# A change to a kernel

A Trainium2 kernel in raw Bass. Each change is traced through the code before it is run; then its result is given, and at the end why.

## The inputs

The reference program's inputs, by name, type and shape:

~~~text
L0_attn_x: float32 [16, 256, 128]
L0_attn_A_log: float32 [128, 16]
L0_attn_D_param: float32 [128]
L0_attn_W_bc: float32 [128, 32]
L0_attn_W_dt: float32 [128, 64]
L0_attn_W_dtproj: float32 [64, 128]
L0_attn_b_dtproj: float32 [128]
L0_ffn_gate_w: float32 [8, 128]
L0_ffn_w1: float32 [8, 128, 512]
L0_ffn_b1: float32 [8, 512]
L0_ffn_w2: float32 [8, 512, 128]
L0_ffn_b2: float32 [8, 128]
L1_attn_W_Q: float32 [128, 128]
L1_attn_W_K: float32 [128, 128]
L1_attn_W_V: float32 [128, 128]
L1_ffn_gamma: float32 [128]
L1_ffn_beta: float32 [128]
L1_ffn_Wg: float32 [8, 128]
L1_ffn_bg: float32 [8]
L1_ffn_W1: float32 [8, 512, 128]
L1_ffn_b1: float32 [8, 512]
L1_ffn_W2: float32 [8, 128, 512]
L1_ffn_b2: float32 [8, 128]
~~~

## The kernel

This version passes the check below. Parts that the changes do not touch are left out, as marked.

~~~python
from contextlib import ExitStack
import concourse.bass as bass
from concourse import mybir
ALU = mybir.AluOpType
ACT = mybir.ActivationFunctionType
AX_X = mybir.AxisListType.X
F32, F16, BF16 = mybir.dt.float32, mybir.dt.float16, mybir.dt.bfloat16
I32, U32 = mybir.dt.int32, mybir.dt.uint32
P = 128
SEQ, SLEN, D = 16, 256, 128
NTOK = SEQ * SLEN
TILES = NTOK // P
GROUPS = 8
TG = TILES // GROUPS
GC = TG * P
NS = 16
RANK = 64
NE = 8
HID = 512
HC = HID // P
HEADS, HD = 16, 8
LN_EPS = 1e-5
TOP_EPS = (1e-9, 1e-8)
BLOCKS = 72
TICKS = ((0, 7, 10, 11, 11, 11, 11, 11), (9,) * GROUPS)
LATE = 6
WINDOW = 4
CR = 4
PR = 4
SUMLAG = 3
FETCHED = 3
BPG = 9
QKV = 2
EXPS = 7
DRAIN = 7
BACK = 4
FR = 3
DOWN = 4
XIN = 4
XR = 8
RR = 4
AHEAD = 4
PAIRS = 2 * TILES
CHUNK = 8
CHUNKS = PAIRS // CHUNK
POOL_HIGH = (1, 4, 6)
assert BLOCKS >= 2 * TILES + NE - 1 and all(sum(t) == BLOCKS for t in TICKS) and BLOCKS % XR == 0 and XR % 2 == 0 and BLOCKS % RR == 0
CLOSE = sum(TICKS[0][:-1]) + NS
class Steps:
    def __init__(self, eng, sem):
        self.eng, self.sem, self.n = eng, sem, 0
    def done(self, ins):
        ins.then_inc(self.sem, 1)
        self.n += 1
    def wait(self):
        self.eng.wait_ge(self.sem, self.n)
    def seq(self, ins):
        self.done(ins)
        self.wait()
def build(nc, a, out):
    ctx = ExitStack()
    with ctx:
        def sb(name, shape, dt=F32):
            return ctx.enter_context(nc.sbuf_tensor(name, shape, dt))
        def ps(name, shape, dt=F32):
            return ctx.enter_context(nc.psum_tensor(name, shape, dt))
        def sem(name):
            return ctx.enter_context(nc.semaphore(name))
        def dram(name, shape, dt):
            return nc.dram_tensor(name, shape, dt, kind="Internal").ap()
        rows_dram = [dram(f"rows{l}", [NTOK, 2 * D], F16) for l in range(2)]
        NRES = 2 * NTOK
# ... lines 73 to 75 left out
        xT = sb("xT", [P, NTOK])
        big = sb("big", [P, NTOK])
# ... lines 78 to 86 left out
        b1_parts = sb("b1_parts", [P, P], F16)
        chosen = sb("chosen", [P, 2 * NE * HC], F16)
        rows = sb("rows", [P, 2, TG, 2 * D], F16)
# ... lines 90 to 93 left out
        b1 = sb("b1", [P, 2 * 2 * NE * HC])
        idf = sb("idf", [P, P])
# ... lines 96 to 98 left out
        ones = sb("ones", [P, P], BF16)
        pick = sb("pick", [96, 2 * NS], BF16)
        wbc = sb("wbc", [P, P])
        wdt = sb("wdt", [P, RANK])
        wdp = sb("wdp", [RANK, D])
        gate = sb("gate", [P, 2, NE])
        wqkv = sb("wqkv", [P, 3 * D])
        gb = sb("gb", [P, 2, D])
        cols = sb("cols", [P, 2 + NS])
        avec = sb("avec", [P, NS])
        bgate = sb("bgate", [P, NE])
        stats = sb("stats", [P, TILES, 6])
        mean = sb("mean", [P, TILES])
        vare = sb("vare", [P, TILES])
        rstd = sb("rstd", [P, TILES])
        ntmp = sb("ntmp", [P, TILES])
        logits = sb("logits", [P, TILES, NE])
# ... lines 116 to 119 left out
        topw = sb("topw", [P, 2, TILES])
# ... lines 121 to 123 left out
        pb = ps("pb", [P, 4, GC])
        ph = ps("ph", [P, 2, HID])
        px = ps("px", [P, 2 * GC], F16)
        po = ps("po", [P, GC])
# ... lines 128 to 130 left out
        s_b1T, s_b1h, s_b1p, s_b2p = sem("s_b1T"), sem("s_b1h"), sem("s_b1p"), sem("s_b2p")
# ... lines 132 to 139 left out
        s_back = [sem(f"s_back{i}") for i in range(BACK)]
        s_out = sem("s_out")
        s_pool = sem("s_pool")
        s_act = sem("s_act")
        s_dve = sem("s_dve")
        s_const = sem("s_const")
        s_aexp = sem("s_aexp")
        s_avec = sem("s_avec")
        s_whi, s_wlo = sem("s_whi"), sem("s_wlo")
        s_var, s_rstd = sem("s_var"), sem("s_rstd")
        s_xn = sem("s_xn")
        s_xnT = sem("s_xnT")
        s_xT = sem("s_xT")
        s_lg = sem("s_lg")
        s_bc, s_parts = sem("s_bc"), sem("s_parts")
        s_low, s_lowout = sem("s_low"), sem("s_lowout")
# ... lines 156 to 161 left out
        s_topw = sem("s_topw")
# ... lines 163 to 172 left out
        s_yT, s_yTT = sem("s_yT"), sem("s_yTT")
        s_att = sem("s_att")
        s_xr, s_xrout = sem("s_xr"), sem("s_xrout")
        s_l1, s_gelu = sem("s_l1"), sem("s_gelu")
        s_l2, s_res = sem("s_l2"), sem("s_res")
        s_x1 = sem("s_x1")
        s_add = sem("s_add")
        s_norm = sem("s_norm")
        s_xf, s_gb = sem("s_xf"), sem("s_gb")
        s_qkv, s_v = sem("s_qkv"), sem("s_v")
        s_qks, s_qke = sem("s_qks"), sem("s_qke")
        s_tran = sem("s_tran")
        block = ctx.enter_context(nc.Block())
# ... lines 186 to 190 left out
        var2, rstd2, tmp2 = (stats[:, :, :].rearrange("p t c -> p (t c)")[:, i * TILES:(i + 1) * TILES] for i in range(3))
# ... lines 192 to 197 left out
        tmp_a, tmp_b = (arena[:, 2 * HID + k * GC:2 * HID + (k + 1) * GC] for k in range(2))
# ... lines 199 to 202 left out
        x_all = x[:, :, :].rearrange("p t c -> p (t c)")
        xf = big[:, :].rearrange("p (t c) -> p t c", t=TILES)
        logits_all = logits[:, :, :].rearrange("p t k -> p (t k)")
        low = res[:, :, :].rearrange("p r c -> p (r c)")[0:RANK, 0:GC]
        product = decay_all.rearrange("p (k t c) -> p k t c", k=2, t=TG)
        py = pb[:, 3, :]
        c_stage = xrow[:, :, :].rearrange("p r c -> p (r c)").bitcast(F32).rearrange("p (k c) -> p k c", k=2)
        SMALL = 20
        def group(g):
            return bass.ds(g * GC, GC)
        def tile(g, t):
            return bass.ds(g * GC + t * P, P)
        def col(i):
            return bass.ds(i, 1)
        def ticks_of(l, g):
            return range(sum(TICKS[l][:g]), sum(TICKS[l][:g + 1]))
        def inverted_at(c):
            return 3 + 2 * c
        def po_of(l, b):
            return pb[:, 3, 0:D] if l == 1 and b % 2 else po[:, 0:D]
        def turned(par):
            return ph[:, 0, :] if par else py
        def xfT(par):
            return tmp_b if par else tmp_a
        def logs(g):
            return tmp_b if g % 2 else tmp_a
        def results(l, i):
            return big[:, i * GC:(i + 1) * GC] if l else decay[:, i, :]
        def highs(e, c):
            for i in range(CHUNK):
                q = c * CHUNK + i
                ins = e.tensor_scalar(high_one[:, c % 2, i, :], count_h[:, 0:BLOCKS], at_f[:, 1, q:q + 1],
                                      float(P * (q + 1)), ALU.is_equal, ALU.mult)
            return ins
        def block_at(tick, lag):
            b = tick - lag
            return b if 0 <= b < BLOCKS else None
        def c_row(at):
            return c_ring[:, at % CR - 2, :] if at % CR >= 2 else work[:, at % CR, :]
        def product_row(at):
            return work[:, 2 + at % PR, :]
        def tick_at(g, n):
            if g == GROUPS - 1:
                return CLOSE - NS + n
            first = LATE if g == 1 else 0
            here = ticks_of(0, g)
            for i, tick in enumerate(here):
                if n == first + (2 * i + 1) * (NS - first) // (2 * len(here)):
                    return tick
            return None
        def experts_of(e):
            values = {}
            def of(b):
                if b not in values:
                    values[b] = e.value_load(eid[0:1, col(b)], min_val=0, max_val=NE - 1)
                return values[b]
            return of
        @block.sync
        def _(e):
# ... lines 262 to 269 left out
                      (cols[:, 1:2], a["D_param"]), (cols[:, 2:2 + NS], a["A_log"]),
                                            (bgate[:, :], a["bg"].to_broadcast([P, NE]))]
            small += [(b1[:, (2 * k + l) * NE * HC:(2 * k + l + 1) * NE * HC], a[f"b1_{l}"])
                      for k in range(2) for l in range(2)]
            small += [(b2_raw[64 * k + l * NE:64 * k + (l + 1) * NE, :], a[f"b2_{l}"].rearrange("o (n d) -> (o n) d", n=NE))
                      for k in range(2) for l in range(2)]
            assert len(small) == SMALL
            for dst, src in small:
                e.dma_start(dst, src).then_inc(s_small, 16)
            def experts(i):
                l, n = i // NE, i % NE
                if i >= 8:
                    e.wait_ge(s_wlo, i - 7)
                e.dma_start(stage[:, i % 8, 0:HID], a[f"w1_{l}"][n]).then_inc(s_stage[i % 8], 16)
            for i in range(8):
                experts(i)
            def second(l):
                for n in range(0, NE, 2):
                    at = (l * NE + n) * HID
                    e.dma_start(w2f[:, at:at + 2 * HID].rearrange("p (n h) -> p n h", n=2),
                                a[f"w2_{l}"][n:n + 2].rearrange("n p h -> p n h")).then_inc(s_w2, 16)
            second(0)
            for dst, src in ((wqkv[:, :], a["wqkv"]), (gb[:, 0, :], a["gamma"].to_broadcast([P, D])),
                             (gb[:, 1, :], a["beta"].to_broadcast([P, D]))):
                e.dma_start(dst, src).then_inc(s_late, 16)
            for l in range(2):
                for g in range(GROUPS):
# ... lines 297 to 299 left out
                    if l == 0:
                        e.wait_ge(s_cT, g + 1)
                        e.dma_start(c_dram[:, group(g)], c_stage[112:128, g % 2, :]).then_inc(s_cst[g % 2], 16)
                        experts(8 + g)
                for k in range(2):
                    e.wait_ge(s_rout[k], 16 * (GROUPS // 2) * (l + 1))
                if l == 0:
                    second(1)
                    for k in range(2):
                        e.wait_ge(s_cst[k], 16 * GROUPS // 2)
                    e.wait_ge(s_topw, 1)
                    for g in range(GROUPS):
                        for n in range(NS):
# ... lines 313 to 360 left out
            def rows_low(l, g):
                e.wait_ge(s_rhi, l * GROUPS + g + 1)
                hi, lo = (rows[:, g % 2, :, k * D:(k + 1) * D] for k in range(2))
                e.tensor_tensor(lo, (xf if l else xn)[:, g * TG:(g + 1) * TG, :], hi, ALU.subtract).then_inc(s_rlo, 1)
# ... lines 365 to 385 left out
                def indices_in(l):
                    for k in range(2):
                        e.wait_ge(s_rout[k], 16 * (GROUPS // 2) * (l + 1))
                    e.wait_ge(s_idx, l + 1)
                def fetch(b):
                    at = l * BLOCKS + b
                    if at >= XR:
                        e.wait_ge(s_xr, (at - XR) // 2 + 1)
                    e.indirect_dma_start(xrow[:, b % XR, :], None, rows_dram[l],
                                         bass.IndirectOffsetOnAxis(row_of[:, b:b + 1], 0)).then_inc(s_row[b % XR], 16)
                def send(b):
                    e.wait_ge(s_res, l * BLOCKS + b + 1)
                    e.indirect_dma_start(res_dram[l], bass.IndirectOffsetOnAxis(pair_of[:, b:b + 1], 0),
                                         res[:, b % RR, :], None, bounds_check=NRES - 1,
                                         oob_is_err=False).then_inc(s_sent[b % RR], 16)
                def blocks_tick(tick):
                    if tick + AHEAD < BLOCKS:
                        fetch(tick + AHEAD)
                    if (b := block_at(tick, DOWN + 2)) is not None:
                        send(b)
                def weigh(at):
                    e.wait_ge(s_c[at % CR], 16 * (at // CR + 1))
                    e.wait_ge(s_scan, at + 1 + NS)
                    e.tensor_tensor(product_row(at), product_row(at), c_row(at), ALU.mult).then_inc(s_prod, 1)
# ... lines 410 to 423 left out
        @block.scalar
        def _(e):
            st = Steps(e, s_act)
            e.sem_inc(s_v, 1)
            e.wait_ge(s_small, 16 * SMALL)
            e.activation(avec[:, :], cols[:, 2:2 + NS], ACT.Exp).then_inc(s_aexp, 1)
            def rstd_of(n):
                e.wait_ge(s_var, n)
                st.seq(e.activation(ntmp[:, :], vare[:, :], ACT.Ln))
                e.activation(rstd[:, :], ntmp[:, :], ACT.Exp, scale=-0.5).then_inc(s_rstd, 1)
            def gate_exp(n):
                e.wait_ge(s_expin, n)
                e.activation(logits_all, logits_all, ACT.Exp).then_inc(s_expout, 1)
            rstd_of(1)
            def channels_out(g):
                e.wait_ge(s_xnT, g + 1)
                e.copy(xT[:, group(g)], py).then_inc(s_xT, 1)
            def low_out(g):
                e.wait_ge(s_low, g + 1)
                if g > 0:
                    e.wait_ge(s_pre, g)
                e.copy(low, pb[0:RANK, 2, :]).then_inc(s_lowout, 1)
            def c_out(g):
                e.wait_ge(s_bc, g + 1)
                if g >= 2:
                    e.wait_ge(s_cst[g % 2], 16 * (g // 2))
                e.copy(c_stage[96:128, g % 2, :], pb[96:128, 1, :]).then_inc(s_cT, 1)
            def softplus(g):
                e.wait_ge(s_pre, g + 1)
                if g >= 2:
                    e.wait_ge(s_delta, g)
                e.activation(logs(g), ph[:, 0, :], ACT.Abs, bias=cols[:, 0:1]).then_inc(s_abs, 1)
                if g % 2:
                    e.wait_ge(s_abs, g + 1)
                    for k in (g - 1, g):
                        st.done(e.activation(logs(k), logs(k), ACT.Exp, scale=-1.0))
                    st.wait()
                    for k in (g - 1, g):
                        e.activation(logs(k), logs(k), ACT.Ln, bias=1.0).then_inc(s_soft, 1)
            def weights_high(i):
                e.wait_ge(s_stage[i % 8], 32 if i >= NE else 16)
                sl = slice(i * HID, (i + 1) * HID)
                e.copy(w1h[:, sl], stage[:, i % 8, 0:HID]).then_inc(s_whi, 1)
            def rows_high(l, g):
                if l == 0:
                    e.wait_ge(s_xn, g + 1)
                else:
                    e.wait_ge(s_gb, g + 1)
                if g >= 2:
                    e.wait_ge(s_rout[g % 2], 16 * (g // 2 + l * GROUPS // 2))
                e.copy(rows[:, g % 2, :, 0:D], (xf if l else xn)[:, g * TG:(g + 1) * TG, :]).then_inc(s_rhi, 1)
# ... lines 475 to 487 left out
            def table_for(function):
                st.seq(e.activation(table[:, :], avec[0:1, 0:1], function))
            def decay_of(g, n):
                e.wait_ge(s_scan, g * NS + (n + 1))
                inner = [v.rearrange("p (s t) -> p s t", t=SLEN)[:, :, 1:SLEN] for v in (decay[:, n, :], big[:, group(g)])]
                e.activation(inner[0], inner[1], ACT.Exp, scale=avec[:, n:n + 1]).then_inc(s_a, 1)
            def block_in(l, b):
                pair = (l * BLOCKS + b) // 2
                e.wait_ge(s_xr, pair + 1)
                if pair >= 2:
                    e.wait_ge(s_l1, 2 * pair - 2)
                e.copy(xrT[:, pair % 2, :], px[:, 0:4 * D]).then_inc(s_xrout, 1)
            def block_gelu(l, b):
                at = l * BLOCKS + b
                e.wait_ge(s_l1, at + 1)
                if at >= FR:
                    e.wait_ge(s_l2, at - FR + 1)
                e.activation(hid_f[:, b % FR, :], ph[:, b % 2, :], ACT.Gelu).then_inc(s_gelu, 1)
            def block_out(l, b):
                at = l * BLOCKS + b
                e.wait_ge(s_l2, at + 1)
                e.wait_ge(s_sent[b % RR], 16 * (at // RR))
                e.copy(res[:, b % RR, :], po_of(l, b)).then_inc(s_res, 1)
            def blocks_tick(l, tick):
                if l == 1 and (b := block_at(tick, DOWN + 1)) is not None:
                    block_out(l, b)
                if (b := block_at(tick, 0)) is not None and b % 2 == 0:
                    block_in(l, b)
                if (b := block_at(tick, 2)) is not None:
                    block_gelu(l, b)
            def scan_group(g, due):
                for n in range(NS):
                    if (tick := tick_at(g, n)) is not None:
                        blocks_tick(0, tick)
                    if n % WINDOW == 0 and 0 < g * NS + n <= (GROUPS - 1) * NS:
                        due.extend(range(g * NS + n - WINDOW, g * NS + n))
                    if due and (tick is None or tick % 2 == 0):
                        for at in due:
                            decay_of(at // NS + 1, at % NS)
                        due.clear()
                        if g > 0:
                            table_for(ACT.Gelu)
                if g == GROUPS - 1:
                    for tick in range(CLOSE, BLOCKS + DRAIN):
                        blocks_tick(0, tick)
            e.wait_ge(s_wlo, 2 * NE)
            e.wait_ge(s_avec, 1)
            for n in range(NS):
                decay_of(0, n)
            due = []
            for g in range(GROUPS):
                scan_group(g, due)
            rstd_of(2)
            def normalise(g):
                for t in range(TG):
                    ins = e.activation(work_all[:, tile(g, t)], x_all[:, tile(g, t)], ACT.Identity,
                                       bias=ntmp[:, col(g * TG + t)], scale=rstd[:, col(g * TG + t)])
                ins.then_inc(s_xn, 1)
            e.wait_ge(s_norm, 1)
            normalise(0)
            normalise(1)
            e.wait_ge(s_var, 3)
            st.seq(e.activation(tmp2, var2, ACT.Ln))
            e.activation(rstd2, tmp2, ACT.Exp, scale=-0.5).then_inc(s_rstd, 1)
            for pair in range(0, GROUPS // 2 - 1):
                for par in range(2):
                    g = pair * 2 + par
                    e.wait_ge(s_xnT, g + (GROUPS + 1))
                    e.copy(xT[:, group(g)], turned(par)).then_inc(s_xT, 1)
                    normalise(g + 2)
            for g in range(GROUPS - 2, GROUPS):
                e.wait_ge(s_xnT, g + (GROUPS + 1))
                e.copy(xT[:, group(g)], turned(g % 2)).then_inc(s_xT, 1)
            for pair in range(0, GROUPS // 2):
                for par in range(2):
                    g = pair * 2 + par
                    rows_high(1, g)
                    e.wait_ge(s_xnT, g + (2 * GROUPS + 1))
                    e.wait_ge(s_lg, g + (GROUPS - 1))
                    e.copy(xfT(par), turned(par)).then_inc(s_xT, 1)
            gate_exp(2)
            def v_out(g):
                e.wait_ge(s_qkv, g + 2)
                if g >= 2:
                    e.wait_ge(s_tran, g)
                e.copy(v_of[g % 2].rearrange("p (t c h) -> p t c h", t=TG, c=HD),
                       pb[:, 2, :].rearrange("p (t h c) -> p t c h", t=TG, c=HD)).then_inc(s_v, 1)
            def head_exps(g):
                for k, at in enumerate((q_of[g % 2], work[:, 1, :])):
                    e.wait_ge(s_qks, g * 2 + (k + 2))
                    e.activation(at, at, ACT.Exp).then_inc(s_qke, 1)
            def head_group(g):
                for i, tick in enumerate(ticks_of(1, g)):
                    blocks_tick(1, tick)
                    if g + 1 < GROUPS:
                        if i == QKV + 1:
                            v_out(g + 1)
                        if i == EXPS:
                            head_exps(g + 1)
            e.wait_ge(s_topw, 2)
            v_out(0)
            head_exps(0)
            for g in range(GROUPS):
                head_group(g)
            for tick in range(BLOCKS, BLOCKS + DRAIN):
                blocks_tick(1, tick)
            for g in range(0, GROUPS):
                e.wait_ge(s_x1, g + (GROUPS + BACK + 1))
                e.dma_start(out[bass.ds(g * GC, GC), :].rearrange("(t p) d -> p t d", p=P),
                            x[:, bass.ds(g * TG, TG), :]).then_inc(s_out, 16)
            e.wait_ge(s_out, 16 * GROUPS)
        @block.tensor
        def _(e):
            e.sem_inc(s_qkv, 1)
            e.wait_ge(s_const, 1)
            e.wait_ge(s_small, 16 * SMALL)
            def to_channels(src, g, dst=py):
                for t in range(TG):
                    ins = e.transpose(dst[:, t * P:(t + 1) * P], src[:, tile(g, t)], idf[:, :])
                ins.then_inc(s_xnT, 1)
            def gate_logits(l, g, src):
                for t in range(TG):
                    at = (g * TG + t) * NE
                    ins = e.matmul(po[:, at:at + NE], src[:, tile(g, t)] if l == 0 else
                                   src[:, t * P:(t + 1) * P], gate[:, l, :], start=True, stop=True)
                ins.then_inc(s_lg, 1)
            def ranks(l):
                e.wait_ge(s_mask, l + 1)
                e.matmul(pb[:, 0, 0:TILES * NE], upper[:, :], mask[:, :], start=True, stop=True)
                e.matmul(pb[:, 1, 0:TILES * NE], ones[:, :], mask[:, :], start=True, stop=True).then_inc(s_rank, 1)
            e.transpose(pb[:, 0, 0:P], b1[:, :], idf[:, :]).then_inc(s_b1T, 1)
            e.wait_ge(s_xn, 1)
            to_channels(work_all, 0)
            for g in range(GROUPS):
                e.wait_ge(s_xT, g + 1)
                if g > 0:
                    e.wait_ge(s_lowout, g)
                e.matmul(pb[0:RANK, 2, :], wdt[:, :], xT[:, group(g)], start=True, stop=True).then_inc(s_low, 1)
                if g > 0:
                    e.wait_ge(s_parts, g)
                    e.wait_ge(s_cT, g)
                e.matmul(pb[:, 1, :], wbc[:, :], xT[:, group(g)], start=True, stop=True).then_inc(s_bc, 1)
                gate_logits(0, g, xT)
                if g + 1 < GROUPS:
# ... lines 632 to 634 left out
                if g > 0:
                    e.wait_ge(s_relu, g)
                e.matmul(ph[:, 0, :], wdp[:, :], low, start=True, stop=True).then_inc(s_pre, 1)
            ranks(0)
            e.wait_ge(s_slot, 1)
            def spread(g, n, bank, ready, c):
                e.matmul(pb[:, bank, :], pick[:, c + n:c + n + 1].to_broadcast([96, P]), parts[0:96, group(g)],
                         start=True, stop=True).then_inc(ready, 1)
            def b_row(g, n):
                at = g * NS + n
                if at >= 3:
                    e.wait_ge(s_scan, NS + at - 2)
                spread(g, n, at % 3, s_bb, 0)
            def y_sum(g, n):
                e.wait_ge(s_prod, g * NS + (n + 1))
                if n == 0:
                    e.wait_ge(s_att, g + 1)
                e.matmul(py, idf[:, :], product_row(g * NS + n), start=(n == 0), stop=(n == NS - 1))\
                    .then_inc(s_ysum, 1)
            def block_turn(l, b):
                at = l * BLOCKS + b
                for k in range(2):
                    e.wait_ge(s_row[(b + k) % XR], 16 * ((at + k) // XR + 1))
                if at >= 2:
                    e.wait_ge(s_xrout, at // 2)
                for k in range(4):
                    ins = e.transpose(px[:, k * D:(k + 1) * D], xrow[:, (b + k // 2) % XR, k % 2 * D:(k % 2 + 1) * D],
                                      idh[:, :])
                ins.then_inc(s_xr, 1)
# ... lines 664 to 693 left out
            def blocks_tick(l, tick, expert):
                if (b := block_at(tick, 0)) is not None and b % 2 == 0:
                    block_turn(l, b)
                if (b := block_at(tick, 2)) is not None:
                    block_up(l, b, expert)
                if (b := block_at(tick, DOWN)) is not None:
                    block_down(l, b, expert)
            def invert(l, c):
                e.wait_ge(s_low1, l * CHUNKS + c + 1)
                for i in range(CHUNK):
                    e.matmul(po[:, 0:BLOCKS], low_one[:, c % 2, i, :], high_one[:, c % 2, i, :],
                             start=(c == 0 and i == 0), stop=False)
                    ins = e.matmul(po[:, 0:BLOCKS], low_one[:, c % 2, i, :], high_row[:, c % 2, i, :],
                                   start=False, stop=(c == CHUNKS - 1 and i == CHUNK - 1))
                ins.then_inc(s_inv, 1)
            def to_tokens(g):
                e.wait_ge(s_yT, g + 1)
                for t in range(TG):
                    ins = e.transpose(py[:, t * P:(t + 1) * P], yT[:, t * P:(t + 1) * P], idf[:, :])
                ins.then_inc(s_yTT, 1)
            def scan_group(g, expert):
                for n in range(NS):
                    if n + 2 < NS:
                        b_row(g, n + 2)
                    elif g + 1 < GROUPS:
                        b_row(g + 1, n + 2 - NS)
                    for c in range(CHUNKS):
                        if inverted_at(c) == g * NS + n:
                            invert(0, c)
                    if n == LATE and g == 1:
                        e.wait_ge(s_b1p, 1)
                        e.wait_ge(s_b2p, 1)
                        e.wait_ge(s_w2, 8 * NE)
                    if n < SUMLAG and g > 0:
                        y_sum(g - 1, NS - SUMLAG + n)
                    if n == SUMLAG and g > 0:
                        to_tokens(g - 1)
                    if n == SUMLAG + 1:
                        y_sum(g, 0)
                    if n > SUMLAG:
                        y_sum(g, n - SUMLAG)
                    if (tick := tick_at(g, n)) is not None:
                        blocks_tick(0, tick, expert)
                if g == GROUPS - 1:
                    for n in range(NS - SUMLAG, NS):
                        y_sum(g, n)
                    for tick in range(CLOSE, BLOCKS + DRAIN):
                        blocks_tick(0, tick, expert)
                    to_tokens(g)
# ... lines 743 to 746 left out
                scan_group(g, expert)
            for g in range(GROUPS):
                e.wait_ge(s_xn, g + (GROUPS + 1))
                if g >= 2:
                    e.wait_ge(s_xT, g + (GROUPS - 1))
                to_channels(work_all, g, turned(g % 2))
            for g in range(GROUPS + 1):
                if g < GROUPS:
                    e.wait_ge(s_gb, g + 1)
                    e.wait_ge(s_xT, g + (2 * GROUPS - 1))
                    to_channels(big, g, turned(g % 2))
                if g > 0:
                    e.wait_ge(s_xT, g + 2 * GROUPS)
                    gate_logits(1, g - 1, xfT((g - 1) % 2))
            ranks(1)
            e.wait_ge(s_slot, 2)
            e.wait_ge(s_late, 48)
            def head_products(g):
                if g > 0:
                    e.wait_ge(s_qks, 2 * g + 1)
                    e.wait_ge(s_v, g + 1)
                for t in range(TG):
                    for k in range(3):
                        ins = e.matmul(pb[:, k, t * D:(t + 1) * D], xT[:, tile(g, t)], wqkv[:, k * D:(k + 1) * D],
                                       start=True, stop=True)
                ins.then_inc(s_qkv, 1)
            def head_group(g, expert):
                for i, tick in enumerate(ticks_of(1, g)):
                    blocks_tick(1, tick, expert)
                    if i == QKV and g + 1 < GROUPS:
                        head_products(g + 1)
# ... lines 778 to 788 left out
        def _(e):
# ... lines 790 to 792 left out
            for free in (s_delta, s_att, s_qks, s_tran):
                e.sem_inc(free, 1)
            def stats_of(src, g):
                for t in range(TG):
                    ins = e.bn_stats(stats[:, bass.ds(g * TG + t, 1), :].rearrange("p a c -> p (a c)"),
                                     src[:, tile(g, t)])
                return ins
            def moments(n):
# ... lines 801 to 803 left out
                st.seq(e.tensor_tensor(ntmp[:, :], ntmp[:, :], ntmp[:, :], ALU.mult))
                st.seq(e.tensor_tensor(vare[:, :], q_even, q_odd, ALU.add))
                e.tensor_scalar(mean[:, :], mean[:, :], 0.5, None, ALU.mult)
                st.seq(e.tensor_scalar(vare[:, :], vare[:, :], 1.0 / D, LN_EPS, ALU.mult, ALU.add))
                e.scalar_tensor_tensor(out=vare[:, :], in0=ntmp[:, :], scalar=0.25, in1=vare[:, :],
                                       op0=ALU.mult, op1=ALU.add).then_inc(s_var, 1)
                e.wait_ge(s_rstd, n)
                st.seq(e.tensor_tensor(ntmp[:, :], rstd[:, :], rstd[:, :], ALU.mult))
                st.seq(e.tensor_tensor(ntmp[:, :], ntmp[:, :], vare[:, :], ALU.mult))
                st.seq(e.tensor_scalar(ntmp[:, :], ntmp[:, :], -0.5, 1.5, ALU.mult, ALU.add))
                st.seq(e.tensor_tensor(rstd[:, :], rstd[:, :], ntmp[:, :], ALU.mult))
            def normalise(dst, src, g):
                for t in range(TG):
                    ins = e.tensor_scalar(dst[:, tile(g, t)], src[:, tile(g, t)],
                                          mean[:, col(g * TG + t)],
                                          rstd[:, col(g * TG + t)], ALU.subtract, ALU.mult)
                return ins
            def lows(l, c):
# ... lines 822 to 827 left out
                if l == 0 or c in POOL_HIGH:
                    e.wait_ge(s_high1, POOL_HIGH.index(c) + CHUNKS + 1 if l else c + 1)
                else:
                    st.seq(highs(e, c))
# ... lines 832 to 834 left out
            def rows_at(l):
                e.wait_ge(s_inv, (l + 1) * CHUNKS)
                v = po[:, 0:BLOCKS]
                st.seq(e.tensor_scalar(empty, v, 0.0, float(NRES + P), ALU.is_equal, ALU.mult))
                st.seq(e.scalar_tensor_tensor(out=pair_of[:, :], in0=v, scalar=float(-P), in1=empty,
                                              op0=ALU.add, op1=ALU.add))
                e.tensor_scalar(row_of[:, :], pair_of[:, :], NTOK - 1, None, ALU.bitwise_and).then_inc(s_idx, 1)
            def route(l):
                full, scratch = [P, TILES, NE], [0]
                def place(n):
                    scratch[0] += n
                    return work_all[:, scratch[0] - n:scratch[0]]
                def tk(v):
                    return v.rearrange("p (t k) -> p t k", t=TILES)
# ... lines 849 to 897 left out
                st.seq(e.tensor_reduce(hit[0:1, :], hits3, AX_X, ALU.add))
                e.tensor_scalar(eid[:, :], hit[0:1, :], float(NE - 1), None, ALU.min).then_inc(s_slot, 1)
                for c in range(CHUNKS if l else 0):
                    lows(l, c)
# ... lines 902 to 907 left out
                st.seq(e.tensor_scalar(sums, sums, 1.0, None, ALU.add))
                st.seq(e.reciprocal(topw[:, 0, :], sums))
                e.tensor_tensor(topw[:, 1, :], topw[:, 0, :], second_e, ALU.mult).then_inc(s_topw, 1)
                e.wait_ge(s_topw, l + 1)
            def combine(l, turn_, q):
                g = turn_ * BACK + q
                e.wait_ge(s_back[q], turn_ * 32 + (32 + l * (32 * GROUPS // BACK)))
                for k in range(2):
                    for t in range(TG):
                        at = x_all[:, tile(g, t)]
                        ins = e.scalar_tensor_tensor(out=at, in0=results(l, 2 * q + k)[:, t * D:(t + 1) * D],
                                                     scalar=topw[:, k, col(g * TG + t)], in1=at,
                                                     op0=ALU.mult, op1=ALU.add)
                    if k == 0:
                        st.seq(ins)
                ins.then_inc(s_x1, 1)
                e.wait_ge(s_x1, g + (BACK + 1 + l * GROUPS))
            for i in range(XIN):
                e.wait_ge(s_x[i], 16)
# ... lines 927 to 934 left out
            e.wait_ge(s_aexp, 1)
            e.tensor_scalar(avec[:, :], avec[:, :], -1.0, None, ALU.mult).then_inc(s_avec, 1)
            def scan_input(g):
                e.wait_ge(s_bc, g + 1)
                pg, left = parts[0:96, group(g)], hid[0:96, 0, :]
                st.seq(e.tensor_copy(pg, pb[0:96, 1, :]))
                e.tensor_tensor(left, pb[0:96, 1, :], pg, ALU.subtract).then_inc(s_parts, 1)
                e.wait_ge(s_parts, g + 1)
                e.tensor_copy(parts[32:64, group(g)], hid[32:64, 0, :])
                st.seq(e.tensor_copy(parts[64:96, group(g)], hid[64:96, 0, :]))
                st.seq(e.tensor_tensor(hid[64:96, 0, :], hid[64:96, 0, :], parts[64:96, group(g)], ALU.subtract))
                st.seq(e.tensor_copy(parts[64:96, group(g)], hid[64:96, 0, :]))
            def above_zero(g):
                e.wait_ge(s_abs, g + 1)
                e.tensor_scalar(big[:, group(g)], ph[:, 0, :], cols[:, 0:1], 0.0, ALU.add, ALU.max).then_inc(s_relu, 1)
            def soft(g, log):
                e.wait_ge(s_soft, g + 1)
                e.wait_ge(s_relu, g + 1)
                e.tensor_tensor(big[:, group(g)], big[:, group(g)], log, ALU.add).then_inc(s_delta, 1)
                st.seq(e.engine_nop())
            AHEAD = 2
            for g in range(AHEAD):
                normalise(work_all, x_all, g).then_inc(s_xn, 1)
            e.wait_ge(s_b1h, 1)
            e.tensor_tensor(b1_parts[64:128, :], pb[64:128, 0, 0:P], b1_parts[64:128, :], ALU.subtract).then_inc(s_b1p, 1)
            scan_input(0)
            above_zero(0)
            for pair in range(0, GROUPS // 2 - 1):
                g = pair * 2
                normalise(work_all, x_all, g + 2).then_inc(s_xn, 1)
                scan_input(g + 1)
                above_zero(g + 1)
                normalise(work_all, x_all, g + 3).then_inc(s_xn, 1)
                scan_input(g + 2)
                for k in range(2):
# ... lines 970 to 975 left out
            e.wait_ge(s_rlo, GROUPS)
            e.wait_ge(s_lg, GROUPS)
            st.seq(e.tensor_copy(logits_all, po[:, 0:TILES * NE]))
            route(0)
            def block_out(l, b):
                at = l * BLOCKS + b
                e.wait_ge(s_l2, at + 1)
                if at >= RR:
                    e.wait_ge(s_sent[b % RR], 16 * (at // RR))
                e.tensor_copy(res[:, b % RR, :], po[:, 0:D]).then_inc(s_res, 1)
            def blocks_tick(l, tick):
                if (b := block_at(tick, DOWN + 1)) is not None:
                    block_out(l, b)
            dx = work[:, 6, :]
            def drive(g, n):
                at = g * NS + n
                e.wait_ge(s_bb, at + 1)
                e.tensor_tensor(pb[:, at % 3, :], dx, pb[:, at % 3, :], ALU.mult).then_inc(s_bx, 1)
            def scan(g, n):
                at = g * NS + n
                e.wait_ge(s_a, at + 1)
                e.wait_ge(s_bx, at + 1)
                if at >= PR:
                    e.wait_ge(s_ysum, at - PR + 1)
                e.tensor_tensor_scan(product_row(at), decay[:, n, :], pb[:, at % 3, :],
                                     0.0, ALU.mult, ALU.add).then_inc(s_scan, 1)
            def weigh(g, n):
                at = g * NS + n
                e.wait_ge(s_c[at % CR], 16 * (at // CR + 1))
                e.wait_ge(s_scan, g * NS + (n + 1 + NS))
                e.tensor_tensor(product_row(at), product_row(at), c_row(at), ALU.mult).then_inc(s_prod, 1)
            def begin_scan(g):
                st.seq(e.tensor_tensor(dx, big[:, group(g)], xT[:, group(g)], ALU.mult))
                drive(g, 0)
            def skip_in(g):
                e.wait_ge(s_ysum, (g + 1) * NS)
                e.scalar_tensor_tensor(out=yT, in0=xT[:, group(g)], scalar=cols[:, 1:2], in1=py,
                                       op0=ALU.mult, op1=ALU.add).then_inc(s_yT, 1)
            def end_scan(g):
                e.wait_ge(s_yTT, g + 1)
                e.tensor_tensor(x_all[:, group(g)], x_all[:, group(g)], py, ALU.add).then_inc(s_att, 1)
            def scan_group(g):
                for n in range(NS):
                    if n + 1 < NS:
                        drive(g, n + 1)
                    if (tick := tick_at(g, n)) is not None:
                        blocks_tick(0, tick)
                    scan(g, n)
                    for c in range(CHUNKS):
                        if inverted_at(c) == g * NS + n + 1:
                            lows(0, c)
                    if inverted_at(CHUNKS) == g * NS + n + 1:
                        rows_at(0)
                    if n >= 1 and g == 0:
                        weigh(g, n - 1)
                    if n == SUMLAG - 1 and g > 0:
                        skip_in(g - 1)
                    if n == SUMLAG and g > 0:
                        end_scan(g - 1)
                if g == 0:
                    weigh(g, NS - 1)
                if g + 1 < GROUPS:
                    begin_scan(g + 1)
                if g == GROUPS - 1:
                    skip_in(g)
                    for tick in range(CLOSE, BLOCKS + DRAIN):
                        blocks_tick(0, tick)
                    end_scan(g)
# ... lines 1044 to 1052 left out
            moments(2)
            e.scalar_tensor_tensor(out=ntmp[:, :], in0=mean[:, :], scalar=-1.0, in1=rstd[:, :],
                                   op0=ALU.mult, op1=ALU.mult).then_inc(s_norm, 1)
            st.seq(e.tensor_tensor(tmp2, rstd[:, :], rstd[:, :], ALU.mult))
            st.seq(e.scalar_tensor_tensor(out=tmp2, in0=vare[:, :], scalar=-LN_EPS, in1=tmp2,
                                          op0=ALU.add, op1=ALU.mult))
            e.tensor_scalar(var2, tmp2, LN_EPS, None, ALU.add).then_inc(s_var, 1)
            e.wait_ge(s_rstd, 3)
            st.seq(e.tensor_tensor(tmp2, rstd2, rstd2, ALU.mult))
            st.seq(e.tensor_tensor(tmp2, tmp2, var2, ALU.mult))
            st.seq(e.tensor_scalar(tmp2, tmp2, -0.5, 1.5, ALU.mult, ALU.add))
            st.seq(e.tensor_tensor(rstd2, rstd2, tmp2, ALU.mult))
            e.wait_ge(s_late, 48)
            def scaled(g):
                e.wait_ge(s_xn, g + (GROUPS + 1))
                for t in range(TG):
                    at, i = tile(g, t), g * TG + t
                    ins = e.scalar_tensor_tensor(out=big[:, at], in0=work_all[:, at], scalar=rstd2[:, i:i + 1],
                                                 in1=gb[:, 0, :], op0=ALU.mult, op1=ALU.mult)
                ins.then_inc(s_xf, 1)
            def shifted(g):
                e.wait_ge(s_xf, g + 1)
                v = big[:, group(g)].rearrange("p (t c) -> p t c", t=TG)
                e.tensor_tensor(v, v, gb[:, 1, :].unsqueeze(1).to_broadcast([P, TG, D]), ALU.add).then_inc(s_gb, 1)
            for g in range(GROUPS):
                scaled(g)
                if g > 0:
                    shifted(g - 1)
            shifted(GROUPS - 1)
            e.wait_ge(s_lg, 2 * GROUPS)
            st.seq(e.tensor_tensor(logits[:, :, :], po[:, 0:TILES * NE].rearrange("p (t k) -> p t k", t=TILES),
                                   bgate[:, :].unsqueeze(1).to_broadcast([P, TILES, NE]), ALU.add))
            e.wait_ge(s_add, GROUPS)
            route(1)
            rows_at(1)
            k_, t_, o_ = (work[:, i, :] for i in (1, 3, 4))
            raw = t_[:, TG * HD * HD:2 * TG * HD * HD]
            qmax, kmax, qsum, ksum = (work[:, 5, i * 64:i * 64 + n] for i, n in enumerate((64, 32, 64, 32)))
            full = [P, HEADS, HD, HD]
            last = [P, HD, HD, HEADS]
            def head_shift(g):
                psq = pb[:, 0, :].rearrange("p (c d) -> p c d", d=HD)
                psk = pb[:, 1, :].rearrange("p (t h d) -> p t d h", t=TG, d=HD)
                e.wait_ge(s_qkv, g + 2)
                e.tensor_reduce(qmax, psq, AX_X, ALU.max)
                st.seq(e.tensor_reduce(kmax.rearrange("p (t d) -> p t d", t=TG), psk, AX_X, ALU.max))
                e.tensor_tensor(q_of[g % 2].rearrange("p (c d) -> p c d", d=HD), psq,
                                qmax.unsqueeze(2).to_broadcast([P, TG * HEADS, HD]), ALU.subtract).then_inc(s_qks, 1)
                e.tensor_tensor(k_.rearrange("p (t d h) -> p t d h", t=TG, d=HD), psk,
                                kmax.rearrange("p (t d) -> p t d", t=TG).unsqueeze(3).to_broadcast(
                                    [P, TG, HD, HEADS]), ALU.subtract).then_inc(s_qks, 1)
            def head_state(g):
                e.wait_ge(s_qke, g * 2 + 2)
# ... lines 1106 to 1147 left out
def kernel(**inputs):
# ... lines 1149 to 1153 left out
    def columns(b):
        return b.reshape(NE, HC, P).transpose(2, 0, 1).reshape(P, NE * HC)
# ... lines 1156 to 1170 left out
    aps = {k: nc.dram_tensor("in_" + k, w.shape, mybir.dt.from_np(w.dtype), kind="ExternalInput").ap()
           for k, w in arrays.items()}
    out = nc.dram_tensor("out", [NTOK, D], F32, kind="ExternalOutput").ap()
# ... lines 1174 to 1177 left out
~~~

## The check

Each version is built for the chip and then run in the instruction-level simulator with its race detector on. The run must end, and the outputs must be finite and agree with the reference within bounds. A version can fail by a data race, a semaphore race, a deadlock, NaN or inf, wrong values, a read of memory that it has not written, or a refusal by the build. The simulator fills memory that was never written with NaN and refuses most reads of bytes that still belong to an earlier tile.

## Change 1, to the kernel above

~~~diff
--- before.py
+++ after.py
@@ -102,6 +102,8 @@
         wdt = sb("wdt", [P, RANK])
         wdp = sb("wdp", [RANK, D])
         gate = sb("gate", [P, 2, NE])
+        gate1 = sb("gate1", [P, NE])
+        gbc = sb("gbc", [P, 2])
         wqkv = sb("wqkv", [P, 3 * D])
         gb = sb("gb", [P, 2, D])
         cols = sb("cols", [P, 2 + NS])
@@ -176,6 +178,7 @@
         s_l1, s_gelu = sem("s_l1"), sem("s_gelu")
         s_l2, s_res = sem("s_l2"), sem("s_res")
         s_x1 = sem("s_x1")
+        s_scl = sem("s_scl")
         s_add = sem("s_add")
         s_norm = sem("s_norm")
         s_xf, s_gb = sem("s_xf"), sem("s_gb")
@@ -207,7 +210,7 @@
         product = decay_all.rearrange("p (k t c) -> p k t c", k=2, t=TG)
         py = pb[:, 3, :]
         c_stage = xrow[:, :, :].rearrange("p r c -> p (r c)").bitcast(F32).rearrange("p (k c) -> p k c", k=2)
-        SMALL = 20
+        SMALL = 22
         def group(g):
             return bass.ds(g * GC, GC)
         def tile(g, t):
@@ -222,8 +225,6 @@
             return pb[:, 3, 0:D] if l == 1 and b % 2 else po[:, 0:D]
         def turned(par):
             return ph[:, 0, :] if par else py
-        def xfT(par):
-            return tmp_b if par else tmp_a
         def logs(g):
             return tmp_b if g % 2 else tmp_a
         def results(l, i):
@@ -273,6 +274,7 @@
                       for k in range(2) for l in range(2)]
             small += [(b2_raw[64 * k + l * NE:64 * k + (l + 1) * NE, :], a[f"b2_{l}"].rearrange("o (n d) -> (o n) d", n=NE))
                       for k in range(2) for l in range(2)]
+            small += [(gbc[:, 0:1], a["gamma"].rearrange("o d -> d o")), (gbc[:, 1:2], a["beta"].rearrange("o d -> d o"))]
             assert len(small) == SMALL
             for dst, src in small:
                 e.dma_start(dst, src).then_inc(s_small, 16)
@@ -429,8 +431,16 @@
             e.activation(avec[:, :], cols[:, 2:2 + NS], ACT.Exp).then_inc(s_aexp, 1)
             def rstd_of(n):
                 e.wait_ge(s_var, n)
-                st.seq(e.activation(ntmp[:, :], vare[:, :], ACT.Ln))
-                e.activation(rstd[:, :], ntmp[:, :], ACT.Exp, scale=-0.5).then_inc(s_rstd, 1)
+                e.activation(rstd[:, :], vare[:, :], ACT.Sqrt).then_inc(s_rstd, 1)
+            def weight(l, g):
+                q = g % BACK
+                e.wait_ge(s_topw, l + 1)
+                e.wait_ge(s_back[q], g // BACK * 32 + (32 + l * (32 * GROUPS // BACK)))
+                for k in range(2):
+                    for t in range(TG):
+                        at = results(l, 2 * q + k)[:, t * D:(t + 1) * D]
+                        ins = e.activation(at, at, ACT.Identity, scale=topw[:, k, col(g * TG + t)])
+                    ins.then_inc(s_scl, 1)
             def gate_exp(n):
                 e.wait_ge(s_expin, n)
                 e.activation(logits_all, logits_all, ACT.Exp).then_inc(s_expout, 1)
@@ -537,6 +547,8 @@
             due = []
             for g in range(GROUPS):
                 scan_group(g, due)
+            for g in range(GROUPS):
+                weight(0, g)
             rstd_of(2)
             def normalise(g):
                 for t in range(TG):
@@ -547,8 +559,7 @@
             normalise(0)
             normalise(1)
             e.wait_ge(s_var, 3)
-            st.seq(e.activation(tmp2, var2, ACT.Ln))
-            e.activation(rstd2, tmp2, ACT.Exp, scale=-0.5).then_inc(s_rstd, 1)
+            e.activation(rstd2, var2, ACT.Sqrt).then_inc(s_rstd, 1)
             for pair in range(0, GROUPS // 2 - 1):
                 for par in range(2):
                     g = pair * 2 + par
@@ -558,13 +569,8 @@
             for g in range(GROUPS - 2, GROUPS):
                 e.wait_ge(s_xnT, g + (GROUPS + 1))
                 e.copy(xT[:, group(g)], turned(g % 2)).then_inc(s_xT, 1)
-            for pair in range(0, GROUPS // 2):
-                for par in range(2):
-                    g = pair * 2 + par
-                    rows_high(1, g)
-                    e.wait_ge(s_xnT, g + (2 * GROUPS + 1))
-                    e.wait_ge(s_lg, g + (GROUPS - 1))
-                    e.copy(xfT(par), turned(par)).then_inc(s_xT, 1)
+            for g in range(GROUPS):
+                rows_high(1, g)
             gate_exp(2)
             def v_out(g):
                 e.wait_ge(s_qkv, g + 2)
@@ -591,10 +597,13 @@
                 head_group(g)
             for tick in range(BLOCKS, BLOCKS + DRAIN):
                 blocks_tick(1, tick)
-            for g in range(0, GROUPS):
-                e.wait_ge(s_x1, g + (GROUPS + BACK + 1))
-                e.dma_start(out[bass.ds(g * GC, GC), :].rearrange("(t p) d -> p t d", p=P),
-                            x[:, bass.ds(g * TG, TG), :]).then_inc(s_out, 16)
+            for g in range(GROUPS + 2):
+                if g < GROUPS:
+                    weight(1, g)
+                if g >= 2:
+                    e.wait_ge(s_x1, g - 2 + (GROUPS + BACK + 1))
+                    e.dma_start(out[bass.ds((g - 2) * GC, GC), :].rearrange("(t p) d -> p t d", p=P),
+                                x[:, bass.ds((g - 2) * TG, TG), :]).then_inc(s_out, 16)
             e.wait_ge(s_out, 16 * GROUPS)
         @block.tensor
         def _(e):
@@ -608,14 +617,16 @@
             def gate_logits(l, g, src):
                 for t in range(TG):
                     at = (g * TG + t) * NE
-                    ins = e.matmul(po[:, at:at + NE], src[:, tile(g, t)] if l == 0 else
-                                   src[:, t * P:(t + 1) * P], gate[:, l, :], start=True, stop=True)
+                    ins = e.matmul(po[:, at:at + NE], src[:, tile(g, t)], gate1[:, :] if l else gate[:, 0, :],
+                                   start=True, stop=True)
                 ins.then_inc(s_lg, 1)
             def ranks(l):
                 e.wait_ge(s_mask, l + 1)
                 e.matmul(pb[:, 0, 0:TILES * NE], upper[:, :], mask[:, :], start=True, stop=True)
                 e.matmul(pb[:, 1, 0:TILES * NE], ones[:, :], mask[:, :], start=True, stop=True).then_inc(s_rank, 1)
-            e.transpose(pb[:, 0, 0:P], b1[:, :], idf[:, :]).then_inc(s_b1T, 1)
+            e.transpose(pb[:, 0, 0:P], b1[:, :], idf[:, :])
+            e.matmul(pb[:, 0, P:P + NE], gbc[:, 1:2].to_broadcast([P, P]), gate[:, 1, :], start=True, stop=True)\
+                .then_inc(s_b1T, 1)
             e.wait_ge(s_xn, 1)
             to_channels(work_all, 0)
             for g in range(GROUPS):
@@ -750,14 +761,11 @@
                 if g >= 2:
                     e.wait_ge(s_xT, g + (GROUPS - 1))
                 to_channels(work_all, g, turned(g % 2))
-            for g in range(GROUPS + 1):
-                if g < GROUPS:
-                    e.wait_ge(s_gb, g + 1)
-                    e.wait_ge(s_xT, g + (2 * GROUPS - 1))
-                    to_channels(big, g, turned(g % 2))
                 if g > 0:
-                    e.wait_ge(s_xT, g + 2 * GROUPS)
-                    gate_logits(1, g - 1, xfT((g - 1) % 2))
+                    e.wait_ge(s_xT, g + GROUPS)
+                    gate_logits(1, g - 1, xT)
+            e.wait_ge(s_xT, 2 * GROUPS)
+            gate_logits(1, GROUPS - 1, xT)
             ranks(1)
             e.wait_ge(s_slot, 2)
             e.wait_ge(s_late, 48)
@@ -808,6 +816,7 @@
                 e.scalar_tensor_tensor(out=vare[:, :], in0=ntmp[:, :], scalar=0.25, in1=vare[:, :],
                                        op0=ALU.mult, op1=ALU.add).then_inc(s_var, 1)
                 e.wait_ge(s_rstd, n)
+                st.seq(e.reciprocal(rstd[:, :], rstd[:, :]))
                 st.seq(e.tensor_tensor(ntmp[:, :], rstd[:, :], rstd[:, :], ALU.mult))
                 st.seq(e.tensor_tensor(ntmp[:, :], ntmp[:, :], vare[:, :], ALU.mult))
                 st.seq(e.tensor_scalar(ntmp[:, :], ntmp[:, :], -0.5, 1.5, ALU.mult, ALU.add))
@@ -911,13 +920,9 @@
                 e.wait_ge(s_topw, l + 1)
             def combine(l, turn_, q):
                 g = turn_ * BACK + q
-                e.wait_ge(s_back[q], turn_ * 32 + (32 + l * (32 * GROUPS // BACK)))
                 for k in range(2):
-                    for t in range(TG):
-                        at = x_all[:, tile(g, t)]
-                        ins = e.scalar_tensor_tensor(out=at, in0=results(l, 2 * q + k)[:, t * D:(t + 1) * D],
-                                                     scalar=topw[:, k, col(g * TG + t)], in1=at,
-                                                     op0=ALU.mult, op1=ALU.add)
+                    e.wait_ge(s_scl, (l * GROUPS + g) * 2 + k + 1)
+                    ins = e.tensor_tensor(x_all[:, group(g)], x_all[:, group(g)], results(l, 2 * q + k), ALU.add)
                     if k == 0:
                         st.seq(ins)
                 ins.then_inc(s_x1, 1)
@@ -956,7 +961,9 @@
             for g in range(AHEAD):
                 normalise(work_all, x_all, g).then_inc(s_xn, 1)
             e.wait_ge(s_b1h, 1)
-            e.tensor_tensor(b1_parts[64:128, :], pb[64:128, 0, 0:P], b1_parts[64:128, :], ALU.subtract).then_inc(s_b1p, 1)
+            e.tensor_tensor(b1_parts[64:128, :], pb[64:128, 0, 0:P], b1_parts[64:128, :], ALU.subtract)
+            e.tensor_tensor(bgate[:, :], bgate[:, :], pb[:, 0, P:P + NE], ALU.add)
+            e.tensor_scalar(gate1[:, :], gate[:, 1, :], gbc[:, 0:1], None, ALU.mult).then_inc(s_b1p, 1)
             scan_input(0)
             above_zero(0)
             for pair in range(0, GROUPS // 2 - 1):
@@ -1058,6 +1065,7 @@
                                           op0=ALU.add, op1=ALU.mult))
             e.tensor_scalar(var2, tmp2, LN_EPS, None, ALU.add).then_inc(s_var, 1)
             e.wait_ge(s_rstd, 3)
+            st.seq(e.reciprocal(rstd2, rstd2))
             st.seq(e.tensor_tensor(tmp2, rstd2, rstd2, ALU.mult))
             st.seq(e.tensor_tensor(tmp2, tmp2, var2, ALU.mult))
             st.seq(e.tensor_scalar(tmp2, tmp2, -0.5, 1.5, ALU.mult, ALU.add))
@@ -1081,6 +1089,8 @@
             shifted(GROUPS - 1)
             e.wait_ge(s_lg, 2 * GROUPS)
             st.seq(e.tensor_tensor(logits[:, :, :], po[:, 0:TILES * NE].rearrange("p (t k) -> p t k", t=TILES),
+                                   rstd2.unsqueeze(2).to_broadcast([P, TILES, NE]), ALU.mult))
+            st.seq(e.tensor_tensor(logits[:, :, :], logits[:, :, :],
                                    bgate[:, :].unsqueeze(1).to_broadcast([P, TILES, NE]), ALU.add))
             e.wait_ge(s_add, GROUPS)
             route(1)
~~~

### Trace

1. Hunks, in order.
- New SBUF `gate1` (32 bytes per partition), `gbc` (8 bytes), semaphore `s_scl`; `SMALL` 20 to 22; `xfT` removed.
- Sync: two DMAs fill `gbc` from gamma and beta.
- ACT: `rstd_of` and the second rstd use Sqrt; new `weight(l, g)` scales `results` in place and increments `s_scl`; the xf copies into `tmp_a`/`tmp_b` go; `rows_high(1, g)` stands alone; output loop is skewed by two.
- PE: layer-1 `gate_logits` uses `xT` and `gate1`; extra matmul into `pb[:, 0, P:P+NE]`; transposes of `big` go.
- DVE: two `reciprocal`s, `combine` as plain adds, `bgate` and `gate1` formed before `s_b1p`, logits multiplied by `rstd2`.

2. Do the `gbc` loads agree in shape and count? `a["gamma"].to_broadcast([P, D])` makes gamma [1, D], so `"o d -> d o"` gives [128, 1], equal to `gbc[:, 0:1]`. The printed list is extended before `assert len(small) == SMALL`, two entries for two. PE and ACT wait `16 * SMALL`, now 352, which is the full sum, so every byte has landed. Descriptors of 4 bytes are slow, but nothing in the Trainium skill forbids them.

3. The startup matmul: stationary `gbc[:, 1:2].to_broadcast([P, P])` in fp32, K = 128, M = 128, moving `gate[:, 1, :]` with N = 8. Each output row holds sum over d of beta[d]*gate[d, j]. It has `start=True` in the bank where the transpose wrote columns 0..127. Does that destroy the transpose? The Trainium skill's PSUM page says `first_mm` clears bits over the bank, not data; nothing accumulates onto columns 0..127 afterwards. The increment of `s_b1T` moved to the matmul; the TensorE page has matmuls completing in program order, so it covers the transpose too.

4. DVE reads bank 0 after `e.wait_ge(s_b1h, 1)`. That signal follows the high part taken from the transpose, hence `s_b1T`, though its own line is left out. The next PE write into bank 0 is `ranks(0)`, behind `s_mask` from DVE's route. PE's work in between goes to banks 1, 2, 3, `po` and `ph`. Operands: `bgate` SBUF plus one PSUM input, legal. `gate1` takes a [P, 1] fp32 scalar. `bgate`, `gate` and `gbc` come by DMA; DVE has waited `s_aexp`, which ACT raises after `s_small`. `gate` itself is already read by PE with no load wait but `s_small`.

5. `s_b1p` now sits on the third of three DVE ops. The queue is FIFO, and the three are mutually independent, so the last completion covers `b1_parts` and `bgate`. PE passes `e.wait_ge(s_b1p, 1)` at g = 1, n = LATE, long before `gate_logits(1, ...)` reads `gate1`. `bgate` is read by DVE after many `st.seq` waits.

6. Is the algebra right? Old xf was work*rstd2*gamma + beta. Its product with the gate is rstd2*(work·(gamma*gate)) + beta·gate. `xT` in the second phase holds the transposed `work_all`, and `po` at `(g*TG+t)*NE` is token by expert, so `rstd2.unsqueeze(2)` over [P, 32, 8] lines up with tile g*TG+t. `bgate` adds bg and beta·gate. Layer 0 copies `po` without `bgate`, so altering it early harms nothing.

7. PE loop over g with `s_xT`, which stands at 8 before it. g = 0: `s_xn` ≥ 9, transposes into `turned(0)`. g = 1: transposes into `turned(1)`, waits 9 (copy of group 0), runs `gate_logits(1, 0, xT)`. g = 5: before writing, `s_xT` ≥ 12, meaning copy 3 done and the odd bank free; then 13, copy 4. g = 7: 14, then 15; last wait 16, logits of group 7. ACT copies group g on `s_xnT` ≥ g + 9, then `normalise(g + 2)`; the last two copies need no further normalise. No cycle. `s_lg` ends at 16, as DVE expects.

8. Waits removed: PE's `s_gb` and `s_xT` 17..24, ACT's `s_xnT` 17..24 and `s_lg`. Does any later write need them? PE no longer reads `big`, and the temporaries are no longer written here. `py` and `ph` reuse by PE in layer 1 comes after `s_xT` ≥ 16, the last ACT read of both. DVE's scratch in `work_all` comes after `s_lg` 16, behind all transposes; its own `scaled` reads precede it. `po` is free: ACT's normalise needs `s_norm`, which DVE raises after its layer-0 `block_out`s. `rows_high(1, g)` keeps `s_gb` ≥ g + 1 and the `s_rout` wait.

9. Square root path: ACT writes sqrt(vare) into `rstd`; DVE waits `s_rstd` n, inverts in place under `st.seq`, then runs the Newton step, which corrects table error. The intermediate ACT use of `ntmp` and `tmp2` vanishes; DVE rewrites both before reading them again. `rstd_of` drops a `st.seq`, and `Steps` counts at build, so later values shift together. `s_var` 3 and `s_rstd` 3 remain matched.

10. `weight(0, g)` against `combine`. g = 0: `s_back[0]` ≥ 32, both gathers fully landed; four Identity ops on `decay[:, 0, :]`, `s_scl` = 1, then k = 1 gives 2. DVE waits 1, adds, `st.seq`, waits 2, adds, `s_x1`. g = 4: `s_back[0]` ≥ 64, whose gather may need `combine` of g = 0, which needs only `s_scl` 2, already raised. g = 7: waits 15 and 16. Layer 1: g = 0 waits 17, with `s_back[0]` ≥ 96. Does scaling hit a slot being refilled? The old reader's release is `s_x1`, and that now follows `s_scl`, so any refill ordered behind `s_x1` is ordered behind the scaling; the gather lines are left out. `topw` of layer 1 is rewritten only after DVE has consumed all layer-0 `s_scl`.

11. Shapes: `results(l, i)` is [P, 512], as is `x_all[:, group(g)]`; layout (t c) in both. `topw[:, k, col(i)]` is a [P, 1] scale, as `rstd[:, col(...)]` already is for Identity. If `decay` were narrow, in-place scaling would round; its declaration is left out, while `big` is fp32.

12. Output loop: iteration 2 runs `weight(1, 2)`, then waits `s_x1` ≥ 13, met by the first layer-1 combine, given that layer 0 ends at 12. Iteration 4 runs `weight(1, 4)`, which can depend on combine 0 of this layer: that needs `s_scl` 18, raised at iteration 0. Iterations 8 and 9 send groups 6 and 7. `s_out` still reaches 128.

13. Weighing: the riskiest new access is ACT's in-place scaling of gathered slots, closed by `e.wait_ge(s_back[q], ...)` before it and `e.wait_ge(s_scl, (l * GROUPS + g) * 2 + k + 1)` before the add that releases the slot. No fault was found. What remains is left-out text: the gather's release, the dtype of `decay`, and builder limits. The forecast is a pass.

Verdict before the run: it passes the check (chance of passing: 83 in 100).

### Result

The version passed the check.

## Why change 1 passed

A near version produced NaN or inf:

~~~text
NonfiniteError: rows has 128 nonfinite elements, 0.1953125%
~~~

From that version to this one (the hunks that bear on the fault; 2 others are left out):

~~~diff
--- before.py
+++ after.py
@@ -430,4 +430,7 @@
             e.wait_ge(s_small, 16 * SMALL)
             e.activation(avec[:, :], cols[:, 2:2 + NS], ACT.Exp).then_inc(s_aexp, 1)
+            def rstd_of(n):
+                e.wait_ge(s_var, n)
+                e.activation(rstd[:, :], vare[:, :], ACT.Sqrt).then_inc(s_rstd, 1)
             def weight(l, g):
                 q = g % BACK
@@ -442,4 +445,5 @@
                 e.wait_ge(s_expin, n)
                 e.activation(logits_all, logits_all, ACT.Exp).then_inc(s_expout, 1)
+            rstd_of(1)
             def channels_out(g):
                 e.wait_ge(s_xnT, g + 1)
@@ -546,4 +550,5 @@
             for g in range(GROUPS):
                 weight(0, g)
+            rstd_of(2)
             def normalise(g):
                 for t in range(TG):
@@ -554,4 +559,6 @@
             normalise(0)
             normalise(1)
+            e.wait_ge(s_var, 3)
+            e.activation(rstd2, var2, ACT.Sqrt).then_inc(s_rstd, 1)
             for pair in range(0, GROUPS // 2 - 1):
                 for par in range(2):
@@ -809,6 +816,6 @@
                 e.scalar_tensor_tensor(out=vare[:, :], in0=ntmp[:, :], scalar=0.25, in1=vare[:, :],
                                        op0=ALU.mult, op1=ALU.add).then_inc(s_var, 1)
-                e.wait_ge(s_var, n)
-                st.seq(e.tensor_scalar(rstd[:, :], vare[:, :], -0.5, None, ALU.mult))
+                e.wait_ge(s_rstd, n)
+                st.seq(e.reciprocal(rstd[:, :], rstd[:, :]))
                 st.seq(e.tensor_tensor(ntmp[:, :], rstd[:, :], rstd[:, :], ALU.mult))
                 st.seq(e.tensor_tensor(ntmp[:, :], ntmp[:, :], vare[:, :], ALU.mult))
@@ -1057,6 +1064,7 @@
             st.seq(e.scalar_tensor_tensor(out=tmp2, in0=vare[:, :], scalar=-LN_EPS, in1=tmp2,
                                           op0=ALU.add, op1=ALU.mult))
-            st.seq(e.tensor_scalar(var2, tmp2, LN_EPS, None, ALU.add))
-            st.seq(e.tensor_scalar(rstd2, var2, -0.5, None, ALU.mult))
+            e.tensor_scalar(var2, tmp2, LN_EPS, None, ALU.add).then_inc(s_var, 1)
+            e.wait_ge(s_rstd, 3)
+            st.seq(e.reciprocal(rstd2, rstd2))
             st.seq(e.tensor_tensor(tmp2, rstd2, rstd2, ALU.mult))
             st.seq(e.tensor_tensor(tmp2, tmp2, var2, ALU.mult))
~~~

The easiest place to break is the reciprocal square root. The Newton lines compute r·(1.5 − 0.5·v·r²), which improves r only if r starts near 1/√v.

The seed comes from `e.activation(rstd[:, :], vare[:, :], ACT.Sqrt)`, then `st.seq(e.reciprocal(rstd[:, :], rstd[:, :]))` behind `e.wait_ge(s_rstd, n)`. `rstd2` has the same pair behind `e.wait_ge(s_rstd, 3)`. In `moments` the variance gets `LN_EPS` added before the root, so it should not be zero there.

The near version has no root at all. It seeds with `vare * -0.5` and `var2 * -0.5`. One Newton step then gives −0.5v·(1.5 − 0.125v³), which grows as v⁴/16 for large v.

The message reports 128 nonfinite elements in `rows`, 0.1953125%, so 65536 elements were checked. That equals one fp16 `rows_high` copy, 128 partitions × `TG` 4 × `D` 128; a `rows_low` write is as large. 128 elements equal one token's `D` values, so likely one token with a large variance left the fp16 range. The message names neither the token nor the layer. The rule, that the seed must approximate 1/√v, comes from the code's arithmetic.

On a chip. No chip run of this version is shown, and a pass in the simulator leaves that open.

The trace in hindsight. The forecast was right. Step 9 decided it for the root: Sqrt, `s_rstd`, reciprocal, Newton. It did not ask what a poor seed would do, and step 13 ranked the scaling of gathered slots as riskier, which the printed hunks between the two versions do not touch. The recounts hold: 352 for `s_small`, `s_xT` 9 to 16, `s_scl` 17 and 18, `s_back[0]` 96, `s_x1` 13. Steps 4 (the `s_b1h` producer), 10 (the refill's release) and 11 (the dtype of `decay`) rested on left-out lines; the pass settles them for the check only.

To carry over. When a change replaces how a reciprocal square root is seeded ahead of a single Newton step, check that the seed really approximates 1/√v, and that the wait on its producer stays before the reciprocal.
